# A change to a kernel

A Trainium2 kernel in raw Bass. Each change is traced through the code before it is run; then its result is given, and at the end why.

## The inputs

From the reference program:

~~~python
kernel_name = 'mk_recurrent_d1_jaxref_r8_cbadb0'
_drawn_inputs = setup_inputs
def setup_inputs(seed: int=0):
    np.random.seed(seed)
    _w = jnp.asarray
    def _L0_attn_setup():
        import jax, jax.numpy as jnp
        import numpy as np
        import math
        D_MODEL = 128
        D_QUERY = 64
        key = jax.random.key(seed)
        k1, k2, k3, k4 = jax.random.split(key, 4)
        X = jax.random.normal(k1, (4, 512, D_MODEL), dtype=jnp.float32)
        Wq = jax.random.normal(k2, (D_MODEL, D_QUERY), dtype=jnp.float32) * (1.0 / math.sqrt(D_MODEL))
        Wk = jax.random.normal(k3, (D_MODEL, D_QUERY), dtype=jnp.float32) * (1.0 / math.sqrt(D_MODEL))
        Wv = jax.random.normal(k4, (D_MODEL, D_MODEL), dtype=jnp.float32) * (1.0 / math.sqrt(D_MODEL))
        return {'X': X, 'Wq': Wq, 'Wk': Wk, 'Wv': Wv}
    _L0_attn_in = _L0_attn_setup()
    def _L0_ffn_setup():
        import jax, jax.numpy as jnp
        import numpy as np
        D = 128
        H = 512
        E = 8
        B, N = (2, 256)
        key = jax.random.key(seed)
        ks = jax.random.split(key, 5)
        x = jax.random.normal(ks[0], (B, N, D), dtype=jnp.float32)
        W1 = jax.random.normal(ks[1], (E, D, H), dtype=jnp.float32) / np.sqrt(D)
        W2 = jax.random.normal(ks[2], (E, H, D), dtype=jnp.float32) / np.sqrt(H)
        Wg = jax.random.normal(ks[3], (D, E), dtype=jnp.float32) / np.sqrt(D)
        bg = jax.random.normal(ks[4], (E,), dtype=jnp.float32) * 0.01
        return {'x': x, 'W1': W1, 'W2': W2, 'Wg': Wg, 'bg': bg}
    _L0_ffn_in = _L0_ffn_setup()
    _d = {'L0_attn_X': _L0_attn_in['X'], 'L0_attn_Wq': _L0_attn_in['Wq'], 'L0_attn_Wk': _L0_attn_in['Wk'], 'L0_attn_Wv': _L0_attn_in['Wv'], 'L0_ffn_W1': _L0_ffn_in['W1'], 'L0_ffn_W2': _L0_ffn_in['W2'], 'L0_ffn_Wg': _L0_ffn_in['Wg'], 'L0_ffn_bg': _L0_ffn_in['bg']}
    _x0 = _d['L0_attn_X']
    _d['L0_attn_X'] = jax.random.normal(jax.random.fold_in(jax.random.key(seed), 1), (32, 256, 128), dtype=_x0.dtype)
    del _x0
    return _d
def setup_inputs(seed=0):
    import zlib
    import numpy as np
    out = dict(_drawn_inputs(seed))
    spreads = {}
    factors = {'L0_ffn_bg': 6.415}
    for name, (base, spread) in spreads.items():
        noise = np.random.default_rng([zlib.crc32(name.encode()), seed]).standard_normal(out[name].shape)
        drawn = base * np.exp(spread * noise) if base else spread * noise
        out[name] = jnp.asarray(drawn.astype(out[name].dtype))
    for name, factor in factors.items():
        out[name] = (out[name] * factor).astype(out[name].dtype)
    return out
~~~

## The kernel

This version passes the check below. Parts that the changes do not touch are left out, as marked.

~~~python
from contextlib import ExitStack
import concourse.bass as bass
from concourse import mybir
P = 128
ALU = mybir.AluOpType
ACT = mybir.ActivationFunctionType
F32 = mybir.dt.float32
F16 = mybir.dt.float16
I32 = mybir.dt.int32
AX = mybir.AxisListType
EPS = 1e-5
BIG = 3.0e38
XN_SCALE = 1024.0
W_TOP = 16384.0
def pipeline(eng, count, unroll, warm, stages):
    last = count + max(lag for lag, _ in stages)
    lo = -(-warm // unroll) * unroll
    turns = max(0, (count - lo) // unroll)
    hi = lo + turns * unroll
    def peeled(s):
        for lag, step in stages:
            k = s - lag
            if 0 <= k < count:
                step(k, k // unroll, k % unroll, k)
    for s in range(min(lo, last) if turns else last):
        peeled(s)
    if turns:
        with eng.Fori(0, turns) as t:
            for j in range(unroll):
                for lag, step in stages:
                    k = lo + j - lag
                    step(t * unroll + k, t + k // unroll, k % unroll, k)
        for s in range(hi, last):
            peeled(s)
def routed_block(nc, X, Wq, Wk, Wv, W1, W2, Wg, bg, out):
    B, T, D = X.shape
    DQ = Wq.shape[1]
    E, _, H = W1.shape
    TOKENS = B * T
    NT = TOKENS // P
    TB = T // P
    GROUP = 4
    NG = NT // GROUP
    HC = H // P
    SLOTS = NT + E
    PAIRS = NT // 2 + E - 1
    VOID = 1 << TOKENS.bit_length()
    NPAD = SLOTS - NT
    ROW = 3 * D + 1
    VW = D + E
# ... lines 51 to 56 left out
    buf = nc.dram_tensor("sorted_rows", (SLOTS * P, ROW), F32, kind="Internal").ap()
    ctx = ExitStack()
    with ctx:
        def sb(name, shape, dt=F32):
            return ctx.enter_context(nc.sbuf_tensor(name, shape, dt))
        def sem(name):
            return ctx.enter_context(nc.semaphore(name))
# ... lines 64 to 66 left out
        v_all = sb("v_all", [P, NT * VW])
        w1_all = sb("w1_all", [P, E * H])
        w1_hi = [sb(f"w1_hi{c}", [P, E * P], F16) for c in range(HC)]
        w1_lo = [sb(f"w1_lo{c}", [P, E * P], F16) for c in range(HC)]
# ... lines 71 to 79 left out
        mask = sb("mask", [P, 2 * P])
# ... lines 81 to 85 left out
        rstd_all = sb("rstd_all", [P, NT])
        shift_all = sb("shift_all", [P, NT])
# ... lines 88 to 92 left out
        def in_work(*shape):
            size = 1
            for n in shape:
                size *= n
            view = work[:, taken[0]:taken[0] + size]
            taken[0] += size
            if len(shape) == 2:
                return view.rearrange("p (a b) -> p a b", a=shape[0])
            return view
# ... lines 102 to 108 left out
        before = sb("before", [P, E])
# ... lines 110 to 121 left out
        ids = sb("ids", [P, NT, 2], I32)
# ... lines 123 to 141 left out
        w_sum = sb("w_sum", [P, HC])
# ... lines 143 to 146 left out
        h_scale = sb("h_scale", [P, 1])
        RB = 4
        y_sb = sb("y_sb", [P, 2, T])
        masked = in_work(2, 3 * P)
        neg_max = sb("neg_max", [P, 2, TB])
        probs = xnT_ring[:, :, 0:3 * P]
        prob_sum = sb("prob_sum", [P, 4, TB])
        inv_sum = sb("inv_sum", [P, 2, TB])
        probsT = sb("probsT", [P, 2, 3 * P])
        rows = in_work(RB * TB, ROW + 1)
        RC = 8
        tile_in = x_all[:, 0:RC * 2 * ROW].rearrange("p (s h r) -> p s h r", s=RC, h=2)
        xs_hi = sb("xs_hi", [P, 2, 2 * P], F16)
# ... lines 160 to 167 left out
        bank = [ctx.enter_context(nc.psum_tensor(f"bank{i}", [P, 512], F32)) for i in range(8)]
        w_loaded = sem("w_loaded")
        w1_loaded = sem("w1_loaded")
# ... lines 171 to 184 left out
        shift_ready = sem("shift_ready")
        xnT_done = sem("xnT_done")
        xnT_ready = sem("xnT_ready")
        xnT_stored = sem("xnT_stored")
        v_done = sem("v_done")
        v_ready = sem("v_ready")
        route_step = sem("route_step")
        counts_in = sem("counts_in")
        counts_done = sem("counts_done")
        w_summed_up = sem("w_summed_up")
        places_ready = sem("places_ready")
        experts_ready = sem("experts_ready")
        pair_rows_ready = sem("pair_rows_ready")
        voids_ready = sem("voids_ready")
        pads_ready = sem("pads_ready")
        w_summed = sem("w_summed")
        scale_ready = sem("scale_ready")
# ... lines 202 to 205 left out
        scores_done = sem("scores_done")
        masked_ready = sem("masked_ready")
        probs_ready = sem("probs_ready")
        probsT_done = sem("probsT_done")
        probsT_ready = sem("probsT_ready")
        att_done = sem("att_done")
        inv_ready = sem("inv_ready")
        row_x = [sem(f"row_x{i}") for i in range(RB)]
        row_xn = sem("row_xn")
        row_ids = sem("row_ids")
        row_att = sem("row_att")
        row_sent = [sem(f"row_sent{i}") for i in range(RB)]
        pads_sent = sem("pads_sent")
        in_loaded = [sem(f"in_loaded{i}") for i in range(RC)]
        xsT_done = sem("xsT_done")
        xs_hi_ready = sem("xs_hi_ready")
# ... lines 222 to 230 left out
        out_sent = [sem(f"out_sent{i}") for i in range(RC)]
        def steady(eng, *waits):
            counts = [n if isinstance(n, int) else eng.to_reg(n) for _, n in waits]
            eng.wait_ge(consts_ready, 3)
            for (s, _), n in zip(waits, counts):
                eng.wait_ge(s, n)
        block = ctx.enter_context(nc.Block())
        @block.sync
        def _(sp):
            def load_x(g, turn, slot, least):
                if least >= 4:
                    sp.wait_ge(x_loaded[slot], 16 * turn)
                sp.dma_start(x_all[:, bass.ds(g * (GROUP * D), GROUP * D)],
                             x_tiles[:, bass.ds(g * GROUP, GROUP), :]).then_inc(x_loaded[slot], 16)
            def load_row_x(i, turn, slot, least):
                if least >= RB:
                    sp.wait_ge(row_sent[slot], 16 * TB * turn)
                sp.dma_start(rows[:, slot * TB:(slot + 1) * TB, 0:D],
                             x_tiles[:, bass.ds(i * TB, TB), :]).then_inc(row_x[slot], 16)
            def load_pair(k, turn, slot, least):
                if least >= RC:
                    sp.wait_ge(out_sent[slot], 32 * turn)
                row = nc.values_load(pair_row_i[0:1, bass.ds(k, 1)], engines=[sp.engine], min_val=0,
                                     max_val=(SLOTS - 2) * P,
                                     skip_runtime_bounds_check_because="at most the last pair's row")
                sp.dma_start(tile_in[:, slot, :, :],
                             buf[bass.ds(row, 2 * P), :].rearrange("(h p) r -> p h r", p=P)
                             ).then_inc(in_loaded[slot], 16)
            def load_rest(g, turn, slot, least):
                if least >= 2:
                    load_x(g, turn, slot, least)
            for g in range(2):
                load_x(g, 0, g, 0)
            sp.dma_start(wvg[:, 0:D], Wv).then_inc(w_loaded, 16)
            sp.dma_start(wvg[:, D:VW], Wg).then_inc(w_loaded, 16)
            sp.dma_start(wq_sb[:, :], Wq).then_inc(w_loaded, 16)
            sp.dma_start(wk_sb[:, :], Wk).then_inc(w_loaded, 16)
            sp.dma_start(bg_sb[:, :], bg_row.partition_broadcast(P)).then_inc(w_loaded, 16)
            pipeline(sp, NG, 4, 4, [(0, load_rest)])
            sp.dma_start(w1_all[:, :].rearrange("p (e h) -> p e h", e=E), w1_dram).then_inc(w1_loaded, 16)
            for i in range(RB):
                load_row_x(i, 0, i, i)
            for c in range(HC):
                sp.dma_start(w2_sb[c][:, :].rearrange("p (e d) -> p e d", d=D),
                             w2_dram[:, :, c, :]).then_inc(w2_loaded, 16)
            pipeline(sp, B - RB, RB, 0, [(0, lambda i, turn, slot, least: load_row_x(
                i + RB, turn + 1, slot, least + RB))])
            sp.wait_ge(pads_sent, 16 * NPAD)
            for slot in range(RB):
                sp.wait_ge(row_sent[slot], 16 * TB * (B // RB))
            sp.wait_ge(pair_rows_ready, 1)
            pipeline(sp, PAIRS, RC, RC, [(0, load_pair)])
            for slot in range(RC):
                sp.wait_ge(out_sent[slot], 32 * len(range(slot, PAIRS, RC)))
        @block.gpsimd
        def _(pool):
            pool.memset(neg_half[:, :], -0.5)
            pool.memset(ones[:, :], 1.0)
            pool.memset(ident[:, :], 0.0).then_inc(const_step, 1)
            pool.memset(mask[:, :], 0.0).then_inc(const_step, 1)
            pool.memset(below[:, :], 1.0).then_inc(const_step, 1)
            pool.wait_ge(const_step, 3)
# ... lines 293 to 296 left out
            pool.affine_select(out=below[:, :], in_=below[:, :], compare_op=ALU.is_gt, fill=0.0,
                               base=0, pattern=[[1, P]], channel_multiplier=-1).then_inc(consts_ready, 1)
            pool.iota(ids[:, :, 0], pattern=[[P, NT]], base=0, channel_multiplier=1).then_inc(consts_ready, 1)
            pool.memset(zeros[:, :], 0.0)
            pool.memset(pad_row[:, 0:3 * D], 0.0)
# ... lines 302 to 306 left out
            pool.iota(pair_no[:, :], pattern=[[1, PAIRS + 2]], base=-1, channel_multiplier=0,
                      allow_small_or_imprecise_dtypes=True).then_inc(consts_ready, 1)
            def rstd_of(g, turn, slot, least):
                steady(pool, (moments_ready, g + 1))
                pool.tensor_scalar(var_eps[:, slot, :], moments[:, slot, :, 1], EPS, None,
                                   ALU.add).then_inc(eps_added, 1)
                pool.wait_ge(eps_added, g + 1)
                pool.tensor_tensor(rstd[:, slot, :], var_eps[:, slot, :], neg_half[:, :],
# ... lines 315 to 317 left out
                pool.tensor_scalar(neg_rstd[:, slot, :], rstd[:, slot, :], -1.0, None,
                                   ALU.mult).then_inc(negated, 1)
                pool.wait_ge(negated, g + 1)
                pool.tensor_tensor(shift_all[:, bass.ds(g * GROUP, GROUP)], moments[:, slot, :, 0],
                                   neg_rstd[:, slot, :], ALU.mult).then_inc(shift_ready, 1)
            pool.wait_ge(consts_ready, 3)
            pipeline(pool, NG, 4, 4, [(0, rstd_of)])
            pool.wait_ge(pads_ready, 1)
            for m in range(NPAD):
                pool.indirect_dma_start(out=buf[:, :], in_=pad_row[:, :], in_offset=None,
                                        out_offset=bass.IndirectOffsetOnAxis(ap=pad_i[:, m:m + 1], axis=0),
                                        bounds_check=SLOTS * P - 1,
                                        oob_is_err=False).then_inc(pads_sent, 16)
            def send(i, turn, slot, least):
                steady(pool, (row_x[slot], 16 * (turn + 1)), (row_xn, i + 1), (row_ids, i + 1),
                       (row_att, i + 1))
                for h in range(TB):
                    r = rows[:, slot * TB + h, :]
                    pool.indirect_dma_start(
                        out=buf[:, :], in_=r[:, 0:ROW], in_offset=None,
                        out_offset=bass.IndirectOffsetOnAxis(ap=r[:, ROW:ROW + 1].bitcast(I32), axis=0),
                        bounds_check=SLOTS * P - 1, oob_is_err=False).then_inc(row_sent[slot], 16)
            pipeline(pool, B, RB, RB, [(0, send)])
            def send_out(k, turn, slot, least):
                steady(pool, (out_ready, k + 1), (ids_ready, k + 1))
                for h in range(2):
                    pool.indirect_dma_start(
                        out=out_rows, in_=tile_out[:, slot, h, :], in_offset=None,
                        out_offset=bass.IndirectOffsetOnAxis(ap=out_ids[:, slot, h:h + 1], axis=0),
                        bounds_check=TOKENS - 1, oob_is_err=False).then_inc(out_sent[slot], 16)
            pipeline(pool, PAIRS, RC, RC, [(0, send_out)])
        @block.scalar
        def _(act):
            act.wait_ge(wT_done, 2)
            act.copy(wqT[:, :], bank[7][0:DQ, 0:P]).then_inc(wT_copied, 1)
            act.copy(wkT[:, :], bank[7][0:DQ, P:2 * P]).then_inc(wT_copied, 1)
            act.wait_ge(a_done, 1)
            act.copy(a_sb[:, :], bank[7][:, 2 * P:3 * P]).then_inc(a_ready, 1)
            def xnT_out(g, turn, slot, least):
                act.wait_ge(xnT_done, g + 1)
                if least >= 2:
                    act.wait_ge(v_done, g - 1)
                act.copy(xnT_ring[:, slot % 2, :], bank[slot % 2][:, :]).then_inc(xnT_ready, 1)
                act.copy(xnT_all[:, bass.ds(g * (GROUP * P), GROUP * P)],
                         bank[slot % 2][:, :]).then_inc(xnT_stored, 1)
            def v_out(g, turn, slot, least):
                act.wait_ge(v_done, g + 1)
                for h in range(2):
                    last = act.copy(v_all[:, bass.ds(g * (GROUP * VW) + h * 2 * VW, 2 * VW)],
                                    bank[2 + 2 * (slot % 2) + h][:, 0:2 * VW])
                last.then_inc(v_ready, 1)
            pipeline(act, NG, 4, 4, [(0, xnT_out), (1, v_out)])
            act.wait_ge(w1_loaded, 16)
            for q in range(HC):
                last = act.activation(w1_lo[q][:, :], w1_all[:, q * E * P:(q + 1) * E * P], ACT.Abs,
                                      accum_out=w_sum[:, q:q + 1])
            last.then_inc(w_summed, 1)
            act.wait_ge(shift_ready, NG)
            def y_out(i, turn, slot, least):
                act.wait_ge(y_done, i + 1)
                if least >= 2:
                    act.wait_ge(scores_done, i - 1)
                act.copy(y_sb[:, slot % 2, :],
                         bank[6 + slot % 2][:, 0:T]).then_inc(y_ready, 1)
            def softmax(i, turn, slot, least):
                s = slot % 2
                act.wait_ge(masked_ready, i + 1)
                if least >= 2:
                    act.wait_ge(probsT_done, i - 1)
                if least >= 4:
                    act.wait_ge(inv_ready, i - 3)
                act.activation(probs[:, s, 0:P], masked[:, s, 0:P], ACT.Exp, bias=neg_max[:, s, 0:1],
                               scale=-1.0, accum_out=prob_sum[:, slot, 0:1])
                act.activation(probs[:, s, P:3 * P], masked[:, s, P:3 * P], ACT.Exp, bias=neg_max[:, s, 1:2],
                               scale=-1.0, accum_out=prob_sum[:, slot, 1:2]).then_inc(probs_ready, 1)
            def rest(i, turn, slot, least):
                if least >= RB:
                    act.wait_ge(row_sent[slot], 16 * TB * turn)
                act.wait_ge(row_x[slot], 16 * (turn + 1))
                for h in range(TB):
                    last = act.activation(rows[:, slot * TB + h, D:2 * D], rows[:, slot * TB + h, 0:D],
                                          ACT.Identity, bias=shift_all[:, bass.ds(i * TB + h, 1)],
                                          scale=rstd_all[:, bass.ds(i * TB + h, 1)])
                last.then_inc(row_xn, 1)
                if least == 0:
                    act.wait_ge(scale_ready, 1)
                act.activation(w1_hi[slot][:, bass.ds(turn * P, P)], w1_all[:, bass.ds(i * P, P)], ACT.Copy,
                               scale=w_scale[:, 0:1]).then_inc(hi_ready, 1)
            pipeline(act, B, 4, 8, [(0, y_out), (1, softmax), (2, rest)])
            def gelu(k, turn, slot, least):
                s = slot % 2
                if least >= 2:
                    act.wait_ge(down_done, k - 1)
                for q in range(2):
                    act.wait_ge(up_done, 2 * k + q + 1)
                    act.activation(hidden[:, s, 2 * q:2 * q + 2, :].rearrange("p c t -> p (c t)"),
                                   bank[2 * s + q][:, :], ACT.Gelu_apprx_tanh,
                                   scale=h_scale[:, 0:1]).then_inc(hidden_ready, 1)
            def tanh(k, turn, slot, least):
                s = slot % 2
                act.wait_ge(down_done, k + 1)
                if least >= 2:
                    act.wait_ge(gate_ready, k - 1)
                act.activation(tanh_y[:, s, :], bank[4 + s][:, 0:2 * D], ACT.Tanh,
                               scale=0.5).then_inc(tanh_ready, 1)
            pipeline(act, PAIRS, 4, 4, [(0, gelu), (1, tanh)])
        @block.vector
        def _(dve):
            def stats_of(g, turn, slot, least):
# ... lines 427 to 429 left out
                for j in range(GROUP):
                    last = dve.bn_stats(stats[:, slot % 2, j, :],
                                        x_all[:, bass.ds(g * (GROUP * D) + j * D, D)])
                last.then_inc(stats_done, 1)
                if least >= 4:
                    dve.wait_ge(xn_ready, g - 3)
                    dve.wait_ge(shift_ready, g - 3)
                steady(dve, (stats_done, g + 1))
                for j in range(GROUP):
                    last = dve.bn_aggr(moments[:, slot, j, :], stats[:, slot % 2, j, :])
                last.then_inc(moments_ready, 1)
            def normalise(g, turn, slot, least):
                dve.wait_ge(rstd_ready, g + 1)
                dve.wait_ge(moments_ready, g + 1)
                if least >= 2:
                    dve.wait_ge(xnT_done, g - 1)
                for j in range(GROUP):
                    last = dve.tensor_scalar(xn_ring[:, slot % 2, j * D:(j + 1) * D],
                                             x_all[:, bass.ds(g * (GROUP * D) + j * D, D)],
                                             moments[:, slot, j, 0:1], rstd[:, slot, j:j + 1],
                                             ALU.subtract, ALU.mult)
                last.then_inc(xn_ready, 1)
            dve.wait_ge(consts_ready, 3)
            pipeline(dve, NG, 4, 4, [(0, stats_of), (1, normalise)])
            steps = [0]
            def then(ins):
                steps[0] += 1
                ins.then_inc(route_step, 1)
                dve.wait_ge(route_step, steps[0])
            lg = logits.rearrange("p (n e) -> p n e", e=E)
            chosen_flat = chosen[:, :, :].rearrange("p e n -> p (e n)")
            running_flat = running[:, :, :].rearrange("p e n -> p (e n)")
            by_tile = chosen[:, :, :].rearrange("p e n -> p n e")
            run_by_tile = running[:, :, :].rearrange("p e n -> p n e")
            dve.wait_ge(v_ready, NG)
            dve.wait_ge(consts_ready, 5)
            dve.wait_ge(w_loaded, 80)
# ... lines 467 to 474 left out
                                   best[:, :, None].broadcast_to([P, NT, E]), ALU.is_equal))
            then(dve.tensor_tensor_scan(running_flat, zeros[:, :], chosen_flat, 0.0, ALU.add, ALU.add))
            dve.memset(before[:, 0:1], 0.0)
            then(dve.tensor_copy(before[:, 1:E], running[:, 0:E - 1, NT - 1]))
            then(dve.tensor_tensor(row_tot[:, :], running[:, :, NT - 1], before[:, :], ALU.subtract))
            dve.engine_nop().then_inc(counts_in, 1)
            dve.wait_ge(w_summed_up, 1)
            then(dve.tensor_reduce(w_top[:, :], bank[4][:, 0:P], AX.X, ALU.max))
            then(dve.tensor_scalar(w_top[:, :], w_top[:, :], 1e-30, None, ALU.max))
            then(dve.tensor_scalar(w_pow[:, :].bitcast(I32), w_top[:, :].bitcast(I32), 0x7F800000, None,
                                   ALU.bitwise_and))
            then(dve.reciprocal(w_recip[:, :], w_pow[:, :]))
            then(dve.tensor_scalar(h_scale[:, :], w_pow[:, :], 1.0 / (W_TOP * XN_SCALE), None, ALU.mult))
            dve.tensor_scalar(w_scale[:, :], w_recip[:, :], W_TOP, None, ALU.mult).then_inc(scale_ready, 1)
            dve.wait_ge(counts_done, 1)
            lower = bank[5][:, 0:E]
# ... lines 491 to 501 left out
            then(dve.tensor_reduce(pos_f[:, :], run_by_tile, AX.X, ALU.add))
            dve.tensor_copy(ids[:, :, 1], pos_f[:, :]).then_inc(places_ready, 1)
            then(dve.tensor_tensor_scan(cum_total[:, :], zeros[:, 0:E], total[:, :], 0.0, ALU.add, ALU.add))
            then(dve.tensor_tensor(cum_total[:, :], cum_total[:, :], total[:, :], ALU.subtract))
# ... lines 506 to 508 left out
            then(dve.tensor_tensor(pad_ge[:, :, :], pad_ge[:, :, :],
                                   total[:, None, :].broadcast_to([P, NPAD, E]), ALU.mult))
            then(dve.tensor_reduce(pad_f[:, :], pad_ge[:, :, :], AX.X, ALU.add))
            dve.tensor_tensor(pad_i[:, :], pad_f[:, :], pad_no[:, :], ALU.add).then_inc(pads_ready, 1)
            dve.wait_ge(scale_ready, 1)
            dve.wait_ge(places_ready, 1)
            def mask_max(i, turn, slot, least):
                s = slot % 2
                if least >= 2:
                    dve.wait_ge(probs_ready, i - 1)
                steady(dve, (scores_done, i + 1))
                dve.tensor_tensor_reduce(masked[:, s, 0:P], bank[s][:, 0:P], mask[:, P:2 * P],
                                         -(DQ ** -0.5), BIG, ALU.add, ALU.min, neg_max[:, s, 0:1])
                dve.tensor_tensor_reduce(masked[:, s, P:3 * P], bank[s][:, P:3 * P], mask[:, :],
                                         -(DQ ** -0.5), BIG, ALU.add, ALU.min,
                                         neg_max[:, s, 1:2]).then_inc(masked_ready, 1)
            def probsT_out(i, turn, slot, least):
                s = slot % 2
                dve.wait_ge(probsT_done, i + 1)
                if least >= 2:
                    dve.wait_ge(att_done, i - 1)
                dve.tensor_copy(probsT[:, s, :], bank[2 + s][:, 0:3 * P]).then_inc(probsT_ready, 1)
            def att_out(i, turn, slot, least):
                s = slot % 2
                dve.wait_ge(probs_ready, i + 1)
                if least >= 2:
                    dve.wait_ge(row_att, i - 1)
                dve.reciprocal(inv_sum[:, s, :], prob_sum[:, slot, :]).then_inc(inv_ready, 1)
                dve.wait_ge(hi_ready, i + 1)
                dve.scalar_tensor_tensor(w1_lo[slot][:, bass.ds(turn * P, P)], w1_all[:, bass.ds(i * P, P)],
                                         w_scale[:, 0:1], w1_hi[slot][:, bass.ds(turn * P, P)], ALU.mult,
                                         ALU.subtract).then_inc(w_split, 1)
                if least >= RB:
                    dve.wait_ge(row_sent[slot], 16 * TB * turn)
                r = rows[:, slot * TB:(slot + 1) * TB, :]
                dve.tensor_copy(r[:, :, 3 * D:3 * D + 2].bitcast(I32),
                                ids[:, bass.ds(i * TB, TB), :]).then_inc(row_ids, 1)
                dve.wait_ge(att_done, i + 1)
                dve.wait_ge(inv_ready, i + 1)
                dve.tensor_tensor(r[:, :, 2 * D:3 * D],
                                  bank[4 + s][:, 0:T].rearrange("p (n d) -> p n d", d=D),
                                  inv_sum[:, s, :, None].broadcast_to([P, TB, D]),
                                  ALU.mult).then_inc(row_att, 1)
            pipeline(dve, B, 4, 8, [(0, mask_max), (1, probsT_out), (2, att_out)])
            then(dve.tensor_scalar(pairs_i[:, :], tiles_i[:, :], 1, None, ALU.add))
            then(dve.tensor_scalar(pairs_i[:, :], pairs_i[:, :], 1, None, ALU.arith_shift_right))
            then(dve.tensor_copy(pairs[:, :], pairs_i[:, :]))
            then(dve.tensor_tensor_scan(pairs_end[:, :], zeros[:, 0:E], pairs[:, :], 0.0, ALU.add, ALU.add))
            then(dve.scalar_tensor_tensor(odd[:, :], pairs[:, :], 2.0, tiles[:, :], ALU.mult, ALU.subtract))
            then(dve.tensor_tensor(pair_ge[:, :, :], pair_no[:, :, None].broadcast_to([P, PAIRS + 2, E]),
# ... lines 559 to 561 left out
            dve.scalar_tensor_tensor(experts_i[:, :], expert[:, 1:PAIRS + 2], float(E),
                                     expert[:, 0:PAIRS + 1], ALU.mult, ALU.add).then_inc(experts_ready, 1)
            then(dve.tensor_tensor(pair_ge[:, :, :], pair_ge[:, :, :],
                                   odd[:, None, :].broadcast_to([P, PAIRS + 2, E]), ALU.mult))
# ... lines 566 to 580 left out
            dve.tensor_scalar(void_i[:, :, :].rearrange("p m h -> p h m"), tile_expert[:, :, :],
                              float(VOID), None, ALU.mult).then_inc(voids_ready, 1)
            def split_xs(k, turn, slot, least):
                s = slot % 2
# ... lines 585 to 587 left out
                xsT = bank[6 + s][:, 0:2 * P]
                dve.tensor_scalar(xs_hi[:, s, :], xsT, XN_SCALE, None, ALU.mult).then_inc(xs_hi_ready, 1)
                if least >= RC:
                    dve.wait_ge(out_sent[slot], 32 * turn)
# ... lines 592 to 598 left out
            def combine(k, turn, slot, least):
# ... lines 600 to 603 left out
                dve.scalar_tensor_tensor(y_gate[:, s, :], tanh_y[:, s, :], 1.0,
                                         bank[4 + s][:, 0:2 * D], ALU.add,
                                         ALU.mult).then_inc(gate_ready, 1)
                dve.wait_ge(gate_ready, k + 1)
                if least >= 2:
# ... lines 609 to 622 left out
        def _(pe):
# ... lines 624 to 629 left out
            def xnT_of(g, turn, slot, least):
                pe.wait_ge(xn_ready, g + 1)
                if least >= 2:
                    pe.wait_ge(xnT_stored, g - 1)
                for j in range(GROUP):
                    last = pe.transpose(bank[slot % 2][:, j * P:(j + 1) * P],
                                        xn_ring[:, slot % 2, j * D:(j + 1) * D], ident[:, :])
                last.then_inc(xnT_done, 1)
            def v_of(g, turn, slot, least):
                pe.wait_ge(xnT_ready, g + 1)
                if least >= 2:
                    pe.wait_ge(v_ready, g - 1)
                for j in range(GROUP):
                    b = bank[2 + 2 * (slot % 2) + j // 2]
                    last = pe.matmul(b[:, (j % 2) * VW:(j % 2 + 1) * VW],
                                     xnT_ring[:, slot % 2, j * P:(j + 1) * P], wvg[:, :],
                                     start=True, stop=True)
                last.then_inc(v_done, 1)
            pipeline(pe, NG, 4, 4, [(0, xnT_of), (1, v_of)])
            pe.wait_ge(a_ready, 1)
            pe.wait_ge(v_ready, NG)
            pe.wait_ge(xnT_stored, NG)
            def route():
                pe.wait_ge(w_summed, 1)
                for q in range(HC):
                    last = pe.matmul(bank[4][:, 0:P], w_sum[:, q:q + 1].broadcast_to([P, P]), ident[:, :],
                                     start=(q == 0), stop=(q == HC - 1))
                last.then_inc(w_summed_up, 1)
                pe.wait_ge(counts_in, 1)
                pe.matmul(bank[5][:, 0:E], below[:, :], row_tot[:, :], start=True, stop=True)
                pe.matmul(bank[5][:, E:2 * E], ones[:, :], row_tot[:, :], start=True,
                          stop=True).then_inc(counts_done, 1)
            def y_of(i, turn, slot, least):
                if least >= 2:
                    pe.wait_ge(y_ready, i - 1)
                pe.matmul(bank[6 + slot % 2][:, 0:T], a_sb[:, :],
                          xnT_all[:, bass.ds(i * T, T)], start=True, stop=True).then_inc(y_done, 1)
            def scores_of(i, turn, slot, least):
                s = slot % 2
                pe.wait_ge(y_ready, i + 1)
                if least >= 2:
                    pe.wait_ge(masked_ready, i - 1)
                pe.matmul(bank[s][:, 0:P], y_sb[:, s, 0:P], xnT_all[:, bass.ds(i * T, P)],
                          start=True, stop=True)
                pe.matmul(bank[s][:, P:3 * P], y_sb[:, s, P:2 * P], xnT_all[:, bass.ds(i * T, T)],
                          start=True, stop=True).then_inc(scores_done, 1)
            def probsT_of(i, turn, slot, least):
                s = slot % 2
                if least == 0:
                    route()
                pe.wait_ge(probs_ready, i + 1)
                if least >= 2:
                    pe.wait_ge(probsT_ready, i - 1)
                for j in range(3):
                    last = pe.transpose(bank[2 + s][:, j * P:(j + 1) * P], probs[:, s, j * P:(j + 1) * P],
                                        ident[:, :])
                last.then_inc(probsT_done, 1)
            def att_of(i, turn, slot, least):
                s = slot % 2
                pe.wait_ge(probsT_ready, i + 1)
                if least >= 2:
                    pe.wait_ge(row_att, i - 1)
                o = bank[4 + s][:, 0:T]
                v0, v1 = (v_all[:, bass.ds(i * (TB * VW) + h * VW, D)] for h in range(TB))
                pe.matmul(o[:, 0:D], probsT[:, s, 0:P], v0, start=True, stop=True)
                pe.matmul(o[:, D:2 * D], probsT[:, s, P:2 * P], v0, start=True, stop=False)
                pe.matmul(o[:, D:2 * D], probsT[:, s, 2 * P:3 * P], v1, start=False,
                          stop=True).then_inc(att_done, 1)
            pipeline(pe, B, 4, 8, [(0, y_of), (1, scores_of), (2, probsT_of), (3, att_of)])
            pe.wait_ge(experts_ready, 1)
            pe.wait_ge(w_split, B)
            pe.wait_ge(w2_loaded, 16 * HC)
            def xsT_of(k, turn, slot, least):
                s = slot % 2
                pe.wait_ge(in_loaded[slot], 16 * (turn + 1))
                if least >= 2:
                    pe.wait_ge(xs_lo_ready, k - 1)
                for h in range(2):
                    last = pe.transpose(bank[6 + s][:, h * P:(h + 1) * P], tile_in[:, slot, h, D:2 * D],
                                        ident[:, :])
                last.then_inc(xsT_done, 1)
            experts = [None]
            def load_experts(k, turn, slot, least):
                experts[0] = nc.values_load(experts_i[0:1, bass.ds(k, 1)], engines=[pe.engine], min_val=0,
                                            max_val=E * E - 1,
                                            skip_runtime_bounds_check_because="each expert is at most E - 1")
            def up(k, turn, slot, least):
# ... lines 717 to 721 left out
                for c in range(HC):
# ... lines 723 to 728 left out
                    if c % 2:
                        last.then_inc(up_done, 1)
            def down(k, turn, slot, least):
                if least == PAIRS - 1:
# ... lines 733 to 738 left out
                for h in range(2):
                    for c in range(HC):
                        last = pe.matmul(bank[4 + s][:, h * D:(h + 1) * D],
                                         hidden[:, s, c, h * P:(h + 1) * P],
                                         w2_sb[c][:, bass.ds(own, D)], start=(c == 0), stop=(c == HC - 1))
                last.then_inc(down_done, 1)
            pipeline(pe, PAIRS, RC, 4, [(1, load_experts), (0, xsT_of), (1, up), (2, down)])
_INS = ['L0_attn_X', 'L0_attn_Wq', 'L0_attn_Wk', 'L0_attn_Wv', 'L0_ffn_W1', 'L0_ffn_W2', 'L0_ffn_Wg', 'L0_ffn_bg']
_OUT = ((32, 256, 128), 'float32')
def kernel(**inputs):
# ... lines 749 to 754 left out
    for name in _INS:
        a = _np.ascontiguousarray(inputs[name])
        arrays[f"in_{name}_dram"] = a
        args.append(nc.dram_tensor(f"in_{name}_dram", a.shape, _mybir.dt.from_np(a.dtype), kind="ExternalInput").ap())
    shape, dtype = _OUT
    args.append(nc.dram_tensor("out_dram", shape, _mybir.dt.from_np(_np.dtype(dtype)), kind="ExternalOutput").ap())
# ... lines 761 to 764 left out
~~~

## The check

Each version is built for the chip and then run in the instruction-level simulator with its race detector on. The run must end, and the outputs must be finite and agree with the reference within bounds. A version can fail by a data race, a semaphore race, a deadlock, NaN or inf, wrong values, a read of memory that it has not written, or a refusal by the build. The simulator fills memory that was never written with NaN and refuses most reads of bytes that still belong to an earlier tile.

## Change 1, to the kernel above

~~~diff
--- before.py
+++ after.py
@@ -150,7 +150,6 @@
         masked = in_work(2, 3 * P)
         neg_max = sb("neg_max", [P, 2, TB])
         probs = xnT_ring[:, :, 0:3 * P]
-        prob_sum = sb("prob_sum", [P, 4, TB])
         inv_sum = sb("inv_sum", [P, 2, TB])
         probsT = sb("probsT", [P, 2, 3 * P])
         rows = in_work(RB * TB, ROW + 1)
@@ -190,6 +189,7 @@
         v_ready = sem("v_ready")
         route_step = sem("route_step")
         counts_in = sem("counts_in")
+        ones_set = sem("ones_set")
         counts_done = sem("counts_done")
         w_summed_up = sem("w_summed_up")
         places_ready = sem("places_ready")
@@ -212,7 +212,6 @@
         inv_ready = sem("inv_ready")
         row_x = [sem(f"row_x{i}") for i in range(RB)]
         row_xn = sem("row_xn")
-        row_ids = sem("row_ids")
         row_att = sem("row_att")
         row_sent = [sem(f"row_sent{i}") for i in range(RB)]
         pads_sent = sem("pads_sent")
@@ -329,8 +328,7 @@
                                         bounds_check=SLOTS * P - 1,
                                         oob_is_err=False).then_inc(pads_sent, 16)
             def send(i, turn, slot, least):
-                steady(pool, (row_x[slot], 16 * (turn + 1)), (row_xn, i + 1), (row_ids, i + 1),
-                       (row_att, i + 1))
+                steady(pool, (row_x[slot], 16 * (turn + 1)), (row_xn, i + 1), (row_att, i + 1))
                 for h in range(TB):
                     r = rows[:, slot * TB + h, :]
                     pool.indirect_dma_start(
@@ -367,43 +365,40 @@
                                     bank[2 + 2 * (slot % 2) + h][:, 0:2 * VW])
                 last.then_inc(v_ready, 1)
             pipeline(act, NG, 4, 4, [(0, xnT_out), (1, v_out)])
-            act.wait_ge(w1_loaded, 16)
-            for q in range(HC):
-                last = act.activation(w1_lo[q][:, :], w1_all[:, q * E * P:(q + 1) * E * P], ACT.Abs,
-                                      accum_out=w_sum[:, q:q + 1])
-            last.then_inc(w_summed, 1)
-            act.wait_ge(shift_ready, NG)
             def y_out(i, turn, slot, least):
                 act.wait_ge(y_done, i + 1)
                 if least >= 2:
                     act.wait_ge(scores_done, i - 1)
                 act.copy(y_sb[:, slot % 2, :],
                          bank[6 + slot % 2][:, 0:T]).then_inc(y_ready, 1)
+            def sum_w1():
+                act.wait_ge(w1_loaded, 16)
+                for q in range(HC):
+                    last = act.activation(w1_lo[q][:, :], w1_all[:, q * E * P:(q + 1) * E * P], ACT.Abs,
+                                          accum_out=w_sum[:, q:q + 1])
+                last.then_inc(w_summed, 1)
             def softmax(i, turn, slot, least):
                 s = slot % 2
+                if least == 0:
+                    sum_w1()
                 act.wait_ge(masked_ready, i + 1)
                 if least >= 2:
                     act.wait_ge(probsT_done, i - 1)
-                if least >= 4:
-                    act.wait_ge(inv_ready, i - 3)
                 act.activation(probs[:, s, 0:P], masked[:, s, 0:P], ACT.Exp, bias=neg_max[:, s, 0:1],
-                               scale=-1.0, accum_out=prob_sum[:, slot, 0:1])
+                               scale=-1.0)
                 act.activation(probs[:, s, P:3 * P], masked[:, s, P:3 * P], ACT.Exp, bias=neg_max[:, s, 1:2],
-                               scale=-1.0, accum_out=prob_sum[:, slot, 1:2]).then_inc(probs_ready, 1)
-            def rest(i, turn, slot, least):
-                if least >= RB:
-                    act.wait_ge(row_sent[slot], 16 * TB * turn)
-                act.wait_ge(row_x[slot], 16 * (turn + 1))
-                for h in range(TB):
-                    last = act.activation(rows[:, slot * TB + h, D:2 * D], rows[:, slot * TB + h, 0:D],
-                                          ACT.Identity, bias=shift_all[:, bass.ds(i * TB + h, 1)],
-                                          scale=rstd_all[:, bass.ds(i * TB + h, 1)])
-                last.then_inc(row_xn, 1)
+                               scale=-1.0).then_inc(probs_ready, 1)
+            def probsT_out(i, turn, slot, least):
+                s = slot % 2
+                act.wait_ge(probsT_done, i + 1)
+                if least >= 2:
+                    act.wait_ge(att_done, i - 1)
+                act.copy(probsT[:, s, :], bank[2 + s][:, 0:3 * P]).then_inc(probsT_ready, 1)
                 if least == 0:
                     act.wait_ge(scale_ready, 1)
                 act.activation(w1_hi[slot][:, bass.ds(turn * P, P)], w1_all[:, bass.ds(i * P, P)], ACT.Copy,
                                scale=w_scale[:, 0:1]).then_inc(hi_ready, 1)
-            pipeline(act, B, 4, 8, [(0, y_out), (1, softmax), (2, rest)])
+            pipeline(act, B, 4, 8, [(0, y_out), (1, softmax), (2, probsT_out)])
             def gelu(k, turn, slot, least):
                 s = slot % 2
                 if least >= 2:
@@ -451,6 +446,16 @@
                 last.then_inc(xn_ready, 1)
             dve.wait_ge(consts_ready, 3)
             pipeline(dve, NG, 4, 4, [(0, stats_of), (1, normalise)])
+            def mask_max(i, turn, slot, least):
+                s = slot % 2
+                if least >= 2:
+                    dve.wait_ge(probs_ready, i - 1)
+                steady(dve, (scores_done, i + 1))
+                dve.tensor_tensor_reduce(masked[:, s, 0:P], bank[s][:, 0:P], mask[:, P:2 * P],
+                                         -(DQ ** -0.5), BIG, ALU.add, ALU.min, neg_max[:, s, 0:1])
+                dve.tensor_tensor_reduce(masked[:, s, P:3 * P], bank[s][:, P:3 * P], mask[:, :],
+                                         -(DQ ** -0.5), BIG, ALU.add, ALU.min,
+                                         neg_max[:, s, 1:2]).then_inc(masked_ready, 1)
             steps = [0]
             def then(ins):
                 steps[0] += 1
@@ -478,6 +483,9 @@
             then(dve.tensor_copy(before[:, 1:E], running[:, 0:E - 1, NT - 1]))
             then(dve.tensor_tensor(row_tot[:, :], running[:, :, NT - 1], before[:, :], ALU.subtract))
             dve.engine_nop().then_inc(counts_in, 1)
+            dve.memset(v_all[:, :].rearrange("p (n v) -> p n v", v=VW)[:, :, D:D + 1], 1.0).then_inc(ones_set, 1)
+            for i in range(2):
+                mask_max(i, 0, i, i)
             dve.wait_ge(w_summed_up, 1)
             then(dve.tensor_reduce(w_top[:, :], bank[4][:, 0:P], AX.X, ALU.max))
             then(dve.tensor_scalar(w_top[:, :], w_top[:, :], 1e-30, None, ALU.max))
@@ -512,44 +520,35 @@
             dve.tensor_tensor(pad_i[:, :], pad_f[:, :], pad_no[:, :], ALU.add).then_inc(pads_ready, 1)
             dve.wait_ge(scale_ready, 1)
             dve.wait_ge(places_ready, 1)
-            def mask_max(i, turn, slot, least):
-                s = slot % 2
-                if least >= 2:
-                    dve.wait_ge(probs_ready, i - 1)
-                steady(dve, (scores_done, i + 1))
-                dve.tensor_tensor_reduce(masked[:, s, 0:P], bank[s][:, 0:P], mask[:, P:2 * P],
-                                         -(DQ ** -0.5), BIG, ALU.add, ALU.min, neg_max[:, s, 0:1])
-                dve.tensor_tensor_reduce(masked[:, s, P:3 * P], bank[s][:, P:3 * P], mask[:, :],
-                                         -(DQ ** -0.5), BIG, ALU.add, ALU.min,
-                                         neg_max[:, s, 1:2]).then_inc(masked_ready, 1)
-            def probsT_out(i, turn, slot, least):
-                s = slot % 2
-                dve.wait_ge(probsT_done, i + 1)
-                if least >= 2:
-                    dve.wait_ge(att_done, i - 1)
-                dve.tensor_copy(probsT[:, s, :], bank[2 + s][:, 0:3 * P]).then_inc(probsT_ready, 1)
             def att_out(i, turn, slot, least):
                 s = slot % 2
-                dve.wait_ge(probs_ready, i + 1)
-                if least >= 2:
-                    dve.wait_ge(row_att, i - 1)
-                dve.reciprocal(inv_sum[:, s, :], prob_sum[:, slot, :]).then_inc(inv_ready, 1)
+                if least >= RB:
+                    dve.wait_ge(row_sent[slot], 16 * TB * turn)
+                dve.wait_ge(row_x[slot], 16 * (turn + 1))
+                r = rows[:, slot * TB:(slot + 1) * TB, :]
+                for h in range(TB):
+                    dve.tensor_scalar(r[:, h, D:2 * D], r[:, h, 0:D], rstd_all[:, bass.ds(i * TB + h, 1)],
+                                      shift_all[:, bass.ds(i * TB + h, 1)], ALU.mult, ALU.add)
+                dve.tensor_copy(r[:, :, 3 * D:3 * D + 2].bitcast(I32),
+                                ids[:, bass.ds(i * TB, TB), :]).then_inc(row_xn, 1)
                 dve.wait_ge(hi_ready, i + 1)
                 dve.scalar_tensor_tensor(w1_lo[slot][:, bass.ds(turn * P, P)], w1_all[:, bass.ds(i * P, P)],
                                          w_scale[:, 0:1], w1_hi[slot][:, bass.ds(turn * P, P)], ALU.mult,
                                          ALU.subtract).then_inc(w_split, 1)
-                if least >= RB:
-                    dve.wait_ge(row_sent[slot], 16 * TB * turn)
-                r = rows[:, slot * TB:(slot + 1) * TB, :]
-                dve.tensor_copy(r[:, :, 3 * D:3 * D + 2].bitcast(I32),
-                                ids[:, bass.ds(i * TB, TB), :]).then_inc(row_ids, 1)
                 dve.wait_ge(att_done, i + 1)
+                att = bank[4 + s][:, 0:TB * (D + 1)].rearrange("p (n d) -> p n d", d=D + 1)
+                if least >= 2:
+                    dve.wait_ge(row_att, i - 1)
+                dve.reciprocal(inv_sum[:, s, :], att[:, :, D]).then_inc(inv_ready, 1)
                 dve.wait_ge(inv_ready, i + 1)
-                dve.tensor_tensor(r[:, :, 2 * D:3 * D],
-                                  bank[4 + s][:, 0:T].rearrange("p (n d) -> p n d", d=D),
+                dve.tensor_tensor(r[:, :, 2 * D:3 * D], att[:, :, 0:D],
                                   inv_sum[:, s, :, None].broadcast_to([P, TB, D]),
                                   ALU.mult).then_inc(row_att, 1)
-            pipeline(dve, B, 4, 8, [(0, mask_max), (1, probsT_out), (2, att_out)])
+            def mask_max_rest(i, turn, slot, least):
+                if least >= 2:
+                    mask_max(i, turn, slot, least)
+            dve.wait_ge(shift_ready, NG)
+            pipeline(dve, B, 4, 8, [(0, mask_max_rest), (2, att_out)])
             then(dve.tensor_scalar(pairs_i[:, :], tiles_i[:, :], 1, None, ALU.add))
             then(dve.tensor_scalar(pairs_i[:, :], pairs_i[:, :], 1, None, ALU.arith_shift_right))
             then(dve.tensor_copy(pairs[:, :], pairs_i[:, :]))
@@ -687,13 +686,15 @@
             def att_of(i, turn, slot, least):
                 s = slot % 2
                 pe.wait_ge(probsT_ready, i + 1)
+                if least == 0:
+                    pe.wait_ge(ones_set, 1)
                 if least >= 2:
                     pe.wait_ge(row_att, i - 1)
-                o = bank[4 + s][:, 0:T]
-                v0, v1 = (v_all[:, bass.ds(i * (TB * VW) + h * VW, D)] for h in range(TB))
-                pe.matmul(o[:, 0:D], probsT[:, s, 0:P], v0, start=True, stop=True)
-                pe.matmul(o[:, D:2 * D], probsT[:, s, P:2 * P], v0, start=True, stop=False)
-                pe.matmul(o[:, D:2 * D], probsT[:, s, 2 * P:3 * P], v1, start=False,
+                o = bank[4 + s]
+                v0, v1 = (v_all[:, bass.ds(i * (TB * VW) + h * VW, D + 1)] for h in range(TB))
+                pe.matmul(o[:, 0:D + 1], probsT[:, s, 0:P], v0, start=True, stop=True)
+                pe.matmul(o[:, D + 1:2 * D + 2], probsT[:, s, P:2 * P], v0, start=True, stop=False)
+                pe.matmul(o[:, D + 1:2 * D + 2], probsT[:, s, 2 * P:3 * P], v1, start=False,
                           stop=True).then_inc(att_done, 1)
             pipeline(pe, B, 4, 8, [(0, y_of), (1, scores_of), (2, probsT_of), (3, att_of)])
             pe.wait_ge(experts_ready, 1)
~~~

### Trace

1. Hunks in order.
- `prob_sum` is removed (16 bytes per partition), and so is the semaphore `row_ids`. `ones_set` is added.
- `send` on gpsimd drops its `row_ids` wait and keeps `row_x`, `row_xn` and `row_att`.
- scalar: the W1 sums move into `sum_w1`, called from `softmax(0)`. The wait on `shift_ready` goes, as do `accum_out` and the `inv_ready` wait. `rest` is replaced by `probsT_out`, which reads banks 2/3, writes `probsT` and then makes `w1_hi`.
- vector: `mask_max` is defined earlier. A memset writes `v_all` column D of each tile. `mask_max(0)` and `mask_max(1)` run before `w_summed_up`. `att_out` now computes the normalised rows, copies the ids and takes sums from banks 4/5. The pipeline is `mask_max_rest` at lag 0 and `att_out` at lag 2.
- tensor: `att_of` uses D + 1 = 129 columns per half and waits on `ones_set` once.

2. Shapes. B = 32, T = 256, TB = 2, D = 128, VW = 136. The attention output takes columns 0:129 and 129:258 of a 512-column bank, so it fits. `att[:, :, D]` is [P, 2], matching `inv_sum[:, s, :]`. The view `att[:, :, 0:D]` is [P, 2, 128]. The second group's `start=True` clears written-bits over the whole bank, but the first group is a single finished matmul, so no later addition depends on its bits. The third matmul adds on columns the second just wrote. The numbers are sound.

3. Do the ones damage the gate logits? Column D of each tile is gate logit 0, produced by `v_out` and used by routing. The routing chain up to `row_tot` comes before the memset on vector, with `then` waiting on each printed step. `dve.wait_ge(v_ready, NG)` orders the scalar writes before the memset. Part of the logit code is left out, but its results feed the printed waited chain. `att_of(0)` waits `ones_set`, 1, so PE reads a set column.

4. Sum correctness. Row sums come from probsT times ones: query half 0 sums keys 0:128, and half 1 sums the two key blocks. The old accumulators covered 0:P and P:3P, the same sets.

5. Does moving the sum and two `mask_max` calls deadlock? PE s=0: `y_of(0)`. s=1: `y_of(1)`, `scores_of(0)`. s=2: `y_of(2)` needs `y_ready` 1, `scores_of(1)` needs `y_ready` 2, then `probsT_of(0)` calls `route()`, needing `w_summed` 1. Scalar s=1 does `y_out(1)`, then `sum_w1()`, before its wait on `masked_ready` 1, so `w_summed` arrives. Vector has incremented `counts_in` before `mask_max(0)` and `mask_max(1)`, whose `scores_done` 1 and 2 come before `route()`. The startup advances.

6. Next trips. PE s=3: `y_of(3)`, `scores_of(2)` with `y_ready` 3, `probsT_of(1)` with `probs_ready` 2, `att_of(0)`. Scalar s=2 supplies these with `y_out(2)` and `softmax(1)`, then `probsT_out(0)`. Vector s=2 is `mask_max(2)` with `scores_done` 3, then `att_out(0)` with `hi_ready` 1 and `att_done` 1. Middle trip s=10: `mask_max(10)` wants `probs_ready` 9, and `att_out(8)` wants `row_sent[0]` 64 (turn 2), which the sends of 0 and 4 give. Last: `att_out(31)` at s=33 wants `att_done` 32, from PE s=34, which needs no later vector step. No cycle appears.

7. The rows. `att_out` waits `row_sent[slot]` and `row_x[slot]` before writing. `row_xn` sits on the id copy, behind the two `tensor_scalar` instructions on the same strict FIFO, and `send` also waits `row_att`, from a later instruction after further waits. `rstd_all` and `shift_all` are covered by `dve.wait_ge(shift_ready, NG)`. Scalar operands are [P, 1] fp32, legal on VectorE.

8. Removed block: vector's `probsT_out`. It used to sit after all routing on vector's queue, so `probsT_ready` 1 also implied vector had finished with the route banks. Who now orders those banks? Bank 5: vector reads `lower = bank[5][:, 0:E]` after `counts_done`; PE's next write there is `att_of(1)`, s=4. Before it PE runs `probsT_of(2)`, needing `probs_ready` 3, hence `softmax(2)`, hence `masked_ready` 3, incremented by `mask_max(2)`, which follows the routing on vector. Bank 5 is ordered.

9. Bank 4: `route()` writes `bank[4][:, 0:P]`, and vector reads it in `dve.tensor_reduce(w_top[:, :], bank[4][:, 0:P], AX.X, ALU.max)` after `w_summed_up`. PE's next write is `att_of(0)` at s=3, columns 0:258. What orders it behind that read?
- `y_of(3)`: `y_ready` 2. `scores_of(2)`: `y_ready` 3 and `masked_ready` 1. The latter comes from `mask_max(0)`, before the reduce.
- `probsT_of(1)`: `probs_ready` 2, from `softmax(1)`, needing `masked_ready` 2 from `mask_max(1)`, also before the reduce. Its `probsT_ready` wait is skipped at least = 1.
- `att_of(0)`: `probsT_ready` 1 and `ones_set` 1. `ones_set` is before the reduce. The `row_att` wait is skipped at least = 0.

10. Could scalar's `scale_ready` wait close it? In `probsT_out(0)` the copy with `.then_inc(probsT_ready, 1)` comes first, and only afterwards `act.wait_ge(scale_ready, 1)`. So `probsT_ready` 1 implies only `probsT_done` 1 and earlier scalar work. `y_out(2)` and `softmax(1)` precede it too. No chain runs from the reduce to `att_of(0)`.

11. The read and write overlap in columns 0:128 of bank 4 on all partitions. In practice the reduce probably starts right after `w_summed_up`, while PE has six transposes, two scores matmuls and a scalar copy to get through. That is timing, not order. The Trainium skill's PSUM page says two engines on one bank and quadrant must be separated by semaphores and that the hardware does not arbitrate.

12. Remaining places. `probsT` is rewritten by scalar only after `att_done` i - 1. Banks 2/3 are rewritten only after `probsT_ready` i - 1. `w1_lo` is written by vector after `hi_ready`, behind scalar's sums. `masked` comes from `in_work`; the definition of `work` is left out, so its early write cannot be judged for aliasing.

13. Weighing: no deadlock and the values look right, but the bank 4 reuse lost its only ordering when the copy moved from vector to scalar. The forecast is a race report between the `w_top` reduce and `att_of(0)`'s first matmul; a pass would need the detector to judge by actual timing.

Verdict before the run: it fails with a data race (chance of passing: 13 in 100).

### Result

The version failed with a data race.

~~~text
PsumBankConflict: PSUM bank conflict (core 0): PE WRITE(bank4) and the earlier DVE READ(bank4) both use PSUM bank 4, partitions 0-31, and nothing orders them: the earlier instruction is DVE instruction #213 and engine PE is only synchronized with DVE instructions through #212.
Prior Instruction I-1818 : DVE TensorReduce wait:S[w_summed_up]>=1 out=[dt.float32@w_top_set:[[1, 128], [1, 1]]] in=[dt.float32@bank4_set:[[512, 128], [1, 128]]] op=AluOpType.max axis=AxisListType.X  update:S[route_step]++1
Current Instruction I-3032 :  PE Matmult wait:S[ones_set]>=1 out=[dt.float32@bank4_set:[[512, 128], [1, 129]]] in=[dt.float32@v_all_set:[[8704, 128], [1, 129]], dt.float32@probsT_set:[[768, 128], [1, 128]]] start_tensor_calc=True stop_tensor_calc=True tile_size=(128, 128) tile_position=(0, 0) 
~~~

## Trying a fix

Step 9 found this fault: `I-1818`, DVE #213, is the `w_top` reduce, and `I-3032` is the first matmul of `att_of(0)`, with PE synchronized only through #212. A repair can put the reduce before that matmul. Having `att_of(0)` wait on `scale_ready` does so without delaying the first scalar copy.

~~~diff
--- before.py
+++ after.py
@@ -689,4 +689,5 @@
                 if least == 0:
                     pe.wait_ge(ones_set, 1)
+                    pe.wait_ge(scale_ready, 1)
                 if least >= 2:
                     pe.wait_ge(row_att, i - 1)
~~~

`scale_ready` follows the reduce and its `route_step` wait, so the matmul comes after the read. After `w_summed_up`, vector needs nothing further from PE to reach it, so no deadlock appears. Bank 5 stays ordered through `masked_ready` 3. The count of one is reached once and never consumed. The remaining risk is that the first race hid another, likeliest where `mask_max(0)` writes `masked` early into `work`, whose definition is left out. A pass is more likely. Chance of passing: 86 in 100.

The patched version passed the check.

The run confirms that `scale_ready` closes the bank 4 race and that the new wait does not deadlock; nothing was run on a chip. The patch cures the fault and keeps the whole change. It gives up a little overlap: `att_of(0)` now also waits for the scaling arithmetic between the reduce and the increment. No other printed place needs mending. The feared aliasing of `masked` raised no report, though `work` stays unseen.

## Why change 1 failed

The rule is in the message and in the Trainium skill's PSUM page: two engines on one bank and quadrant must be ordered by semaphore, since hardware does not arbitrate.

Before the change at least two chains protected these lines. `probsT_ready` 1 was incremented by DVE after all routing, and `probs_ready` 1 needed `masked_ready` 1 from a `mask_max(0)` that also followed it. The race needed both moves: the copy to scalar, and `mask_max(0)` and `mask_max(1)` ahead of the reduce.

A chip is exposed too: an overlap would give a collision error or wrong data, though the intervening PE work makes an actual overlap unlikely (not run).

The trace in hindsight. Steps 9 and 10 decided it: they listed PE's waits at s=3 up to `att_of(0)` and showed that none brings the reduce with it. Step 1 gives the wrong size for `prob_sum`: [P, 4, TB] in fp32 with TB = 2 is 32 bytes per partition, not 16. Step 13 is wrong that the copy's move took the only ordering: the old `mask_max(0)`, behind the routing, gave a second one. Neither slip changes the forecast. Step 8's chain for bank 5 through `masked_ready` 3 holds in the printed code, and the patched version passed with no further wait for that bank. The result settles that the checker judges by ordering and not by timing, the doubt left in step 13. Step 3 rested partly on left-out logit lines, and step 12 left the aliasing of `work` open; the patched version speaks for both in the simulator only.

To carry over. When an instruction that increments a semaphore moves to another engine or earlier in its queue, list what the old semaphore also implied about that engine's earlier reads and writes, and check each first-trip reuse of a bank or buffer where the loop's own wait is skipped.
